# A change to a kernel

A Trainium2 kernel in Tile for eight cores. Each change is traced through the code before it is run; then its result is given, and at the end why.

## The inputs

From the reference program:

~~~python
kernel_name = 'mk_seq_preln_d1_jaxref_r4_37a244'
_drawn_inputs = setup_float32
def setup_float32(seed: int=0):
    np.random.seed(seed)
    _w = jnp.asarray
    def _L0_attn_setup():
        import jax, jax.numpy as jnp
        import numpy as np
        EPS = 1e-06
        def _feature_map(x):
            return jax.nn.elu(x) + 1.0
        key = jax.random.key(0)
        ks = jax.random.split(key, 4)
        B, L, C = (4, 2048, 256)
        s = 1.0 / np.sqrt(C)
        x = jax.random.normal(ks[0], (B, L, C), dtype=jnp.float32)
        Wq = jax.random.normal(ks[1], (C, C), dtype=jnp.float32) * s
        Wk = jax.random.normal(ks[2], (C, C), dtype=jnp.float32) * s
        Wv = jax.random.normal(ks[3], (C, C), dtype=jnp.float32) * s
        bq = jnp.zeros((C,), jnp.float32)
        bk = jnp.zeros((C,), jnp.float32)
        bv = jnp.zeros((C,), jnp.float32)
        return {'x': x, 'Wq': Wq, 'bq': bq, 'Wk': Wk, 'bk': bk, 'Wv': Wv, 'bv': bv}
    _L0_attn_in = _L0_attn_setup()
    def _L0_ffn_setup():
        import jax, jax.numpy as jnp
        import numpy as np
        D_MODEL = 256
        NUM_EXPERTS = 8
        HIDDEN = 1024
        TOP_K = 2
        key = jax.random.key(0)
        ks = jax.random.split(key, 6)
        x = jax.random.normal(ks[0], (2, 256, D_MODEL), dtype=jnp.float32)
        gate_w = jax.random.normal(ks[1], (NUM_EXPERTS, D_MODEL), dtype=jnp.float32) * (1.0 / np.sqrt(D_MODEL))
        w1 = jax.random.normal(ks[2], (NUM_EXPERTS, HIDDEN, D_MODEL), dtype=jnp.float32) * (1.0 / np.sqrt(D_MODEL))
        b1 = jax.random.normal(ks[3], (NUM_EXPERTS, HIDDEN), dtype=jnp.float32) * 0.01
        w2 = jax.random.normal(ks[4], (NUM_EXPERTS, D_MODEL, HIDDEN), dtype=jnp.float32) * (1.0 / np.sqrt(HIDDEN))
        b2 = jax.random.normal(ks[5], (NUM_EXPERTS, D_MODEL), dtype=jnp.float32) * 0.01
        return {'x': x, 'gate_w': gate_w, 'w1': w1, 'b1': b1, 'w2': w2, 'b2': b2}
    _L0_ffn_in = _L0_ffn_setup()
    _d = {'L0_attn_x': _L0_attn_in['x'], 'L0_attn_Wq': _L0_attn_in['Wq'], 'L0_attn_bq': _L0_attn_in['bq'], 'L0_attn_Wk': _L0_attn_in['Wk'], 'L0_attn_bk': _L0_attn_in['bk'], 'L0_attn_Wv': _L0_attn_in['Wv'], 'L0_attn_bv': _L0_attn_in['bv'], 'L0_ffn_gate_w': _L0_ffn_in['gate_w'], 'L0_ffn_w1': _L0_ffn_in['w1'], 'L0_ffn_b1': _L0_ffn_in['b1'], 'L0_ffn_w2': _L0_ffn_in['w2'], 'L0_ffn_b2': _L0_ffn_in['b2']}
    _x0 = _d['L0_attn_x']
    _d['L0_attn_x'] = jax.random.normal(jax.random.fold_in(jax.random.key(0), 1), (1, 4096, 256), dtype=_x0.dtype)
    del _x0
    return _d
def setup_float32(seed=0):
    import zlib
    import numpy as np
    out = dict(_drawn_inputs(seed))
    spreads = {'L0_attn_bq': (0.0, 0.8), 'L0_attn_bk': (0.0, 0.8), 'L0_attn_bv': (0.0, 0.1)}
    factors = {'L0_attn_Wq': 2.801, 'L0_ffn_b1': 8.0, 'L0_ffn_b2': 8.0}
    for name, (base, spread) in spreads.items():
        noise = np.random.default_rng([zlib.crc32(name.encode()), seed]).standard_normal(out[name].shape)
        drawn = base * np.exp(spread * noise) if base else spread * noise
        out[name] = jnp.asarray(drawn.astype(out[name].dtype))
    for name, factor in factors.items():
        out[name] = (out[name] * factor).astype(out[name].dtype)
    return out
def setup_inputs():
    return {k: jnp.asarray(v).astype(jnp.bfloat16) for k, v in setup_float32(0).items()}
~~~

## The kernel

This version passes the check below.

~~~python
import ml_dtypes
import numpy as np
from concourse import mybir
import concourse.bass as bass
from concourse.libnrt import PhysicalAddress, get_dma_mask_from_physical, logical_to_physical_core_id
BF = mybir.dt.bfloat16
F16 = mybir.dt.float16
F32 = mybir.dt.float32
I32 = mybir.dt.int32
U32 = mybir.dt.uint32
ACT = mybir.ActivationFunctionType
ALU = mybir.AluOpType
ET = mybir.EngineType
AX = mybir.AxisListType
G8 = [list(range(8))]
NE = 8
def input_shard_spec():
    c = ("core_a", "core_b", "hbm")
    return {
        "L0_attn_x": (None, c, None),
        "L0_ffn_w1": (c, None, None),
        "L0_ffn_b1": (c, None),
        "L0_ffn_w2": (c, None, None),
    }
def kernel(tc, ins, outs):
    nc = tc.nc
    x = ins["L0_attn_x"]
    out = outs[0]
    with (
        tc.sbuf_pool(name="cst", bufs=1) as cp,
        tc.sbuf_pool(name="ovl", bufs=1) as op,
        tc.psum_pool(name="gen", bufs=6) as gp,
        tc.psum_pool(name="acc", bufs=1) as qp,
    ):
        def bank(dt=F32):
            t = gp.tile([128, 512 if dt == F32 else 1024], dt, name="bank", tag="bank")
            return t
        top = [0]
        def early(name, shape, dt):
            n = 4 if dt == F32 else 2
            for d in shape[1:]:
                n *= d
            t = op.tile(shape, dt, name=name, offset=top[0])
            top[0] += (n + 31) // 32 * 32
            assert top[0] <= 32768
            return t
        RB = 65536
        RC = RB + 16384
        manual = tc.manual_schedule()
        manual.__enter__()
        xs = early("xs", [128, 4, 256], BF)
        wkv = early("wkv", [128, 2, 512], BF)
        w1s = op.tile([128, 8, 256], BF, name="w1s", offset=RB)
        wq = early("wq", [128, 2, 256], BF)
        rows = cp.tile([32, 128], BF, name="rows")
        b1r = early("b1r", [128, 1024], BF)
        w2s = op.tile([128, 2, 1024], BF, name="w2s", offset=RB + 4096)
        bkv = cp.tile([128, 512], BF, name="bkv")
        bqr = cp.tile([128, 256], BF, name="bqr")
        two = cp.tile([128, 128], BF, name="two")
        ones = cp.tile([128, 128], BF, name="ones")
        nc.vector.memset(ones[:], 1.0)
        nc.vector.memset(bkv[:], 0.0)
        nc.vector.memset(bkv[0:2, 0:256], 1.0)
        nc.vector.memset(b1r[:].bitcast(F32), 0.0)
        nc.gpsimd.memset(bqr[:], 0.0)
        nc.gpsimd.memset(bqr[0:2, :], 1.0)
        nc.vector.memset(two[:], 0.0)
        nc.vector.memset(two[0:2, :], 1.0)
        xv = x[0].rearrange("(p i) d -> p i d", p=128)
        w1v = ins["L0_ffn_w1"][0].rearrange("(n p) d -> p n d", p=128)
        for i in range(4):
            (nc.scalar if i == 3 else nc.sync).dma_start(out=xs[:, i, :], in_=xv[:, i, :])
        nc.scalar.preload_act_table_set("natural_log_exp_and_others")
        nc.scalar.dma_start(out=bkv[0:1, 0:256], in_=ins["L0_attn_bk"][:].unsqueeze(0))
        nc.scalar.dma_start(out=bkv[0:1, 256:512], in_=ins["L0_attn_bv"][:].unsqueeze(0))
        nc.sync.dma_start(out=wkv[:, :, 0:256], in_=ins["L0_attn_Wk"].rearrange("(k p) c -> p k c", p=128))
        nc.sync.dma_start(out=wkv[:, :, 256:512], in_=ins["L0_attn_Wv"].rearrange("(k p) c -> p k c", p=128))
        nc.sync.dma_start(out=w1s[:, 0:1, :], in_=w1v[:, 0:1, :])
        nc.sync.dma_start(out=b1r[0:1, :], in_=ins["L0_ffn_b1"][:, :])
        nc.sync.dma_start(out=w2s[:], in_=ins["L0_ffn_w2"][0].rearrange("(m p) h -> p m h", p=128))
        nc.sync.dma_start(out=wq[:], in_=ins["L0_attn_Wq"].rearrange("(k p) c -> p k c", p=128))
        nc.sync.dma_start(out=bqr[0:1, :], in_=ins["L0_attn_bq"][:].unsqueeze(0))
        nc.sync.dma_start(out=w1s[:, 1:8, :], in_=w1v[:, 1:8, :])
        nc.sync.dma_start(out=rows[16:32, :], in_=ins["L0_ffn_gate_w"].rearrange("e (j p) -> (e j) p", p=128))
        nc.sync.dma_start(out=rows[0:16, :], in_=ins["L0_ffn_b2"].rearrange("e (j p) -> (e j) p", p=128))
        one = ones[:]
        eps = cp.tile([128, 1], F32, name="eps")
        nc.vector.memset(eps[:], 1e-5)
        neg1 = cp.tile([128, 1], F32, name="neg1")
        nc.vector.memset(neg1[:], -1.0)
        dif = cp.tile([128, 128], F32, name="dif")
        nc.gpsimd.iota(dif[:], [[1, 128]], base=0, channel_multiplier=-1, allow_small_or_imprecise_dtypes=True)
        ident = cp.tile([128, 128], BF, name="ident")
        nc.vector.tensor_scalar(out=ident[:], in0=dif[:], scalar1=0.0, scalar2=None, op0=ALU.is_equal)
        nident = early("nident", [128, 128], BF)
        nc.vector.tensor_scalar(out=nident[:], in0=ident[:], scalar1=-1.0, scalar2=None, op0=ALU.mult)
        last = early("last", [128, 128], BF)
        nc.vector.memset(last[:], 0.0)
        nc.vector.memset(last[0:1, 127:128], 1.0)
        xn2 = [cp.tile([128, 256], BF, name=f"xn2_{i}") for i in range(4)]
        vaug = early("vaug", [128, 4, 8, 33], BF)
        epr = cp.tile([128, 8], BF, name="epr")
        hi = float(np.asarray(1e-6 / 128, dtype=ml_dtypes.bfloat16))
        nc.gpsimd.memset(epr[0:64, :], hi)
        nc.gpsimd.memset(epr[64:128, :], (1e-6 - 64 * hi) / 64)
        hdif = cp.tile([128, 4], F32, name="hdif")
        nc.gpsimd.iota(hdif[:], [[-32, 4]], base=0, channel_multiplier=1, allow_small_or_imprecise_dtypes=True)
        iota8 = cp.tile([128, 8], F32, name="iota8")
        nc.gpsimd.iota(iota8[:], [[1, 8]], base=0, channel_multiplier=0, allow_small_or_imprecise_dtypes=True)
        iota1 = cp.tile([128, 512], F16, name="iota1")
        nc.gpsimd.iota(iota1[:], [[1, 512]], base=1, channel_multiplier=0, allow_small_or_imprecise_dtypes=True)
        sid = cp.tile([128, 8], F32, name="sid")
        nc.gpsimd.iota(sid[:], [[128, 8]], base=0, channel_multiplier=1, allow_small_or_imprecise_dtypes=True)
        pm = [op.tile([128, 4, 512], BF, name=f"pm{e}", offset=32768 + 4096 * e) for e in range(NE)]
        def clear(*es):
            for e in es:
                nc.gpsimd.memset(pm[e][:].rearrange("p i c -> p (i c)").bitcast(F32), 0.0)
        clear(0, 1, 2, 3)
        pmx = cp.tile([128, 4, 1536], BF, name="pmx")
        cum = cp.tile([128, 9], F32, name="cum")
        nc.gpsimd.memset(cum[:, 0:1], 0.0)
        zer = cp.tile([128, 8], F32, name="zer")
        wte = cp.tile([128, 4, 10], BF, name="wte")
        nc.gpsimd.iota(wte[:, :, 8], [[0, 4]], base=1, channel_multiplier=1, allow_small_or_imprecise_dtypes=True)
        nc.gpsimd.iota(wte[:, :, 9], [[128, 4]], base=0, channel_multiplier=0, allow_small_or_imprecise_dtypes=True)
        nc.gpsimd.memset(zer[:], 0.0)
        for i in range(4):
            nc.gpsimd.memset(xn2[i][:, 255:256], 1.0)
        ypsum = [qp.tile([128, 512], F32, name=f"ypsum{m}") for m in range(2)]
        wide = ones[:].unsqueeze(1).to_broadcast([128, 4, 128])
        for u in range(7):
            nc.tensor.matmul(ypsum[u % 2][:].rearrange("p (a c) -> p a c", a=4), lhsT=one, rhs=wide, start=True, stop=True)
        def rstd(out, tmp, var):
            nc.scalar.activation(out=tmp, in_=var, func=ACT.Ln, bias=eps[:])
            nc.scalar.activation(out=out, in_=tmp, func=ACT.Exp, scale=-0.5)
        st = cp.tile([128, 4, 6], F32, name="st")
        mv = cp.tile([128, 4, 2], F32, name="mv")
        lnv = cp.tile([128, 4], F32, name="lnv")
        rs = cp.tile([128, 4], F32, name="rs")
        xn = early("xn", [128, 4, 256], BF)
        xnt = early("xnt", [128, 2, 512], BF)
        tbs = [bank(BF) for _ in range(2)]
        kps = [bank() for _ in range(2)]
        vps = [bank() for _ in range(2)]
        sqx = cp.tile([128, 256], F32, name="sqx")
        sx = cp.tile([128, 2], F32, name="sx")
        mx2 = cp.tile([128, 1], F32, name="mx2")
        for c, f in enumerate((ACT.Copy, ACT.Square)):
            nc.scalar.activation(out=sqx[:], in_=xs[:, 3, :], func=f, accum_out=sx[:, c:c + 1])
        for i in range(2):
            nc.vector.bn_stats(out=st[:, i, :], in_=xs[:, i, :])
        for i in range(2):
            nc.vector.bn_aggr(out=mv[:, i, :], in_=st[:, i, :])
        nc.vector.scalar_tensor_tensor(out=mx2[:], in0=sx[:, 0:1], scalar=1.0 / 65536.0, in1=sx[:, 0:1], op0=ALU.mult, op1=ALU.mult)
        nc.vector.bn_stats(out=st[:, 2, :], in_=xs[:, 2, :])
        nc.vector.scalar_tensor_tensor(out=mv[:, 3, 1:2], in0=sx[:, 1:2], scalar=1.0 / 256.0, in1=mx2[:], op0=ALU.mult, op1=ALU.subtract)
        nc.vector.bn_aggr(out=mv[:, 2, :], in_=st[:, 2, :])
        nc.vector.tensor_scalar(out=mv[:, 3, 0:1], in0=sx[:, 0:1], scalar1=1.0 / 256.0, scalar2=None, op0=ALU.mult)
        pieces = [(0, 1), (1, 2), (2, 4), (4, 6), (6, 8)]
        w1o = [op.tile([128, 2, hi - lo, 128], BF, name=f"w1o{lo}", offset=RB + 8192 + 512 * lo) for lo, hi in pieces]
        w2o = op.tile([128, 2048], BF, name="w2o", offset=RB + 12288)
        rstd(rs[:, 0:2], lnv[:, 0:2], mv[:, 0:2, 1])
        def bias(ts, b, c):
            nc.tensor.matmul(ts[b][:].rearrange("p (i c) -> p i c", i=2), lhsT=two[:], rhs=bkv[:, c:c + 256].unsqueeze(1).to_broadcast([128, 2, 256]), start=True, stop=False, skip_group_check=True)
        def project(ts, b, c):
            for u in range(2):
                for k in range(2):
                    nc.tensor.matmul(ts[b][:, u * 256:(u + 1) * 256], lhsT=xnt[:, k, b * 256 + u * 128:b * 256 + (u + 1) * 128], rhs=wkv[:, k, c:c + 256], start=False, stop=(k == 1), skip_group_check=True)
        def fold(ps, lo, n):
            v = ps.rearrange("p (k j t) -> p k j t", k=2, j=n)
            for j in range(n):
                nc.tensor.matmul(v[:, :, j, :], lhsT=w1s[:, lo + j, 255:256].to_broadcast([128, 128]), rhs=nident[:].unsqueeze(1).to_broadcast([128, 2, 128]), start=True, stop=False, skip_group_check=True)
                for k in range(2):
                    nc.tensor.matmul(v[:, k, j, :], lhsT=w1s[:, lo + j, k * 128:(k + 1) * 128], rhs=ident[:], start=False, stop=(k == 0), skip_group_check=True)
                nc.tensor.matmul(v[:, 1, j, :], lhsT=last[:], rhs=b1r[:, (lo + j) * 128:(lo + j + 1) * 128], start=False, stop=True, skip_group_check=True)
        def turn_xn(b):
            for u in range(2):
                for k in range(2):
                    nc.tensor.transpose(tbs[b][:, k * 256 + u * 128:k * 256 + u * 128 + 128], xn[:, 2 * b + u, k * 128:(k + 1) * 128], ident[:])
        bias(kps, 0, 0)
        bias(kps, 1, 0)
        rstd(rs[:, 2:4], lnv[:, 2:4], mv[:, 2:4, 1])
        ex = [early(f"ex{b}", [128, 512], BF) for b in range(2)]
        kf = early("kf", [128, 4, 256], BF)
        for i in range(4):
            nc.vector.tensor_scalar(out=xn[:, i, :], in0=xs[:, i, :], scalar1=mv[:, i, 0:1], scalar2=rs[:, i:i + 1], op0=ALU.subtract, op1=ALU.mult)
        for k in range(2):
            nc.tensor.transpose(tbs[0][:, k * 128:(k + 1) * 128], xn[:, 0, k * 128:(k + 1) * 128], ident[:])
        for k in range(2):
            nc.tensor.matmul(ypsum[1][:, k * 128:(k + 1) * 128], lhsT=xn[:, 1, k * 128:(k + 1) * 128], rhs=ident[:], start=True, stop=True)
        bias(vps, 0, 256)
        turn_xn(1)
        for u, src in enumerate((tbs[0], ypsum[1])):
            nc.scalar.activation(out=xnt[:, :, u * 128:(u + 1) * 128], in_=src[:, 0:256].rearrange("p (k t) -> p k t", k=2), func=ACT.Copy)
        nc.vector.tensor_copy(out=xnt[:, :, 256:512], in_=tbs[1][:, 0:512].rearrange("p (k t) -> p k t", k=2))
        project(kps, 0, 0)
        bias(vps, 1, 256)
        project(kps, 1, 0)
        upper = cp.tile([128, 128], BF, name="upper")
        nc.vector.tensor_scalar(out=upper[:], in0=dif[:], scalar1=0.0, scalar2=None, op0=ALU.is_gt)
        nc.vector.memset(vaug[:, :, :, 32:33], 1.0)
        hge = cp.tile([128, 4], F32, name="hge")
        nc.vector.tensor_scalar(out=hge[:], in0=hdif[:], scalar1=0.0, scalar2=None, op0=ALU.is_ge)
        hmask = cp.tile([128, 4], F32, name="hmask")
        nc.vector.scalar_tensor_tensor(out=hmask[:], in0=hdif[:], scalar=32.0, in1=hge[:], op0=ALU.is_lt, op1=ALU.mult)
        kvg = early("kvg", [128, 8, 66], F32)
        w1g = [cp.tile([128, 8, 256 * (hi - lo)], BF, name=f"w1g{lo}") for lo, hi in pieces]
        w2g = [cp.tile([128, 8, 512], BF, name=f"w2g{b}") for b in range(4)]
        coll = tc.collective(replica_groups=G8, shared_outs=[kvg[:], *[w[:] for w in w1g + w2g]], sems=10)
        cc = coll.__enter__()
        incs = {}
        def send(n, dst, src):
            incs[n] = (cc.sems[n], cc.remote_dma_broadcast_einops(dst, src, remote_sem=cc.sems[n], repeat="R p f -> S p R f"), dst)
        def recv(n):
            sem, inc, dst = incs[n]
            cc.wait_inc(sem, inc, acquire=[dst])
        fold(ypsum[0][:, 0:256], 0, 1)
        for b in range(2):
            project(vps, b, 256)
        for b in range(2):
            nc.scalar.activation(out=ex[b][:], in_=kps[b][:], func=ACT.Exp, bias=neg1[:])
            nc.vector.scalar_tensor_tensor(out=kf[:, 2 * b:2 * b + 2, :].rearrange("p i c -> p (i c)"), in0=ex[b][:], scalar=1.0, in1=kps[b][:], op0=ALU.min, op1=ALU.max)
            if b == 0:
                nc.vector.tensor_copy(out=w1o[0][:].rearrange("p k j t -> p (k j t)"), in_=ypsum[0][:, 0:256])
        send(1, w1g[0][:], w1o[0][:].rearrange("p k j t -> p (k j t)"))
        clear(4, 5)
        for b in range(2):
            nc.scalar.activation(out=vaug[:, 2 * b:2 * b + 2, :, 0:32], in_=vps[b][:].rearrange("p (i h c) -> p i h c", i=2, h=8), func=ACT.Copy)
        qf = [early(f"qf{h}", [128, 512], BF) for h in range(2)]
        exq = [early(f"exq{hh}", [128, 512], BF) for hh in range(2)]
        qps = []
        def query(hh):
            ps = bank()
            qps.append(ps)
            nc.tensor.matmul(ps[:].rearrange("p (a c) -> p a c", a=4), lhsT=bqr[:, hh * 128:(hh + 1) * 128], rhs=wide, start=True, stop=False)
            for k in range(2):
                nc.tensor.matmul(ps[:], lhsT=wq[:, k, hh * 128:(hh + 1) * 128], rhs=xnt[:, k, :], start=False, stop=(k == 1))
            nc.scalar.activation(out=exq[hh][:], in_=ps[:], func=ACT.Exp, bias=neg1[:])
        query(0)
        kvp = ypsum[1]
        for i in range(4):
            for hh in range(2):
                nc.tensor.matmul(kvp[:, hh * 256:hh * 256 + 132], lhsT=kf[:, i, hh * 128:(hh + 1) * 128], rhs=vaug[:, i, 4 * hh:4 * hh + 4, :].rearrange("p h c -> p (h c)"), start=(i == 0 and hh == 0), stop=(i == 3), skip_group_check=True)
        query(1)
        kvc = cp.tile([128, 2, 33], F32, name="kvc")
        kvv = kvp[:].rearrange("p (h c) -> p h c", h=2)
        for b in range(4):
            nc.vector.tensor_copy(out=kvc[32 * b:32 * b + 32, :, :], in_=kvv[32 * b:32 * b + 32, :, 33 * b:33 * b + 33])
        send(0, kvg[:], kvc[:].rearrange("p h c -> p (h c)"))
        def turn_w1(q, copy):
            lo, hi = pieces[q]
            n = hi - lo
            ps = bank()
            fold(ps[:, 0:256 * n], lo, n)
            flat = w1o[q][:].rearrange("p k j t -> p (k j t)")
            copy(flat, ps[:, 0:256 * n])
            return lambda: send(1 + q, w1g[q][:], flat)
        def act_copy(out, in_):
            nc.scalar.activation(out=out, in_=in_, func=ACT.Copy)
        def dve_copy(out, in_):
            nc.vector.tensor_copy(out=out, in_=in_)
        nc.vector.scalar_tensor_tensor(out=qf[0][:], in0=exq[0][:], scalar=1.0, in1=qps[0][:], op0=ALU.min, op1=ALU.max)
        rps = bank(BF)
        nc.tensor.transpose(rps[:, 0:32], rows[:], ident[0:32, 0:32])
        smf = cp.tile([128, 16], F32, name="smf")
        gt = cp.tile([128, 2, 8], BF, name="gt")
        nc.vector.tensor_copy(out=gt[:], in_=rps[:, 16:32].rearrange("p (e k) -> p k e", k=2))
        turn_w1(1, act_copy)()
        nc.scalar.activation(out=smf[:], in_=rps[:, 0:16], func=ACT.Copy)
        turn_w1(2, act_copy)()
        nc.vector.scalar_tensor_tensor(out=qf[1][:], in0=exq[1][:], scalar=1.0, in1=qps[1][:], op0=ALU.min, op1=ALU.max)
        sgp = bank()
        for k in range(2):
            nc.tensor.matmul(sgp[:, 0:8], lhsT=one, rhs=gt[:, k, :], start=(k == 0), stop=(k == 1))
        sgn = cp.tile([128, 8], F32, name="sgn")
        gc = cp.tile([128, 2, 8], F32, name="gc")
        gs = cp.tile([128, 2, 2, 8], BF, name="gs")
        nc.scalar.activation(out=sgn[:], in_=sgp[:, 0:8], func=ACT.Copy, scale=-1.0 / 256.0)
        turn_w1(3, act_copy)()
        nc.gpsimd.tensor_tensor(out=gc[:], in0=gt[:], in1=sgn[:].unsqueeze(1).to_broadcast([128, 2, 8]), op=ALU.add)
        nc.gpsimd.tensor_copy(out=gs[:, 0, :, :], in_=gc[:])
        nc.gpsimd.tensor_tensor(out=gs[:, 1, :, :], in0=gc[:], in1=gs[:, 0, :, :], op=ALU.subtract)
        def turn_w2(q, n):
            ps = bank(BF)
            for j in range(n):
                for m in range(2):
                    c = j * 256 + m * 128
                    nc.tensor.transpose(ps[:, c:c + 128], w2s[:, m, (2 * q + j) * 128:(2 * q + j + 1) * 128], ident[:])
            return ps[:, 0:256 * n]
        tb = bank(BF)
        for i in range(4):
            for k in range(2):
                nc.tensor.transpose(tb[:, k * 512 + i * 128:k * 512 + i * 128 + 128], xs[:, i, k * 128:(k + 1) * 128], ident[:])
        xt = early("xt", [128, 2, 512], BF)
        act_copy(xt[:].rearrange("p k t -> p (k t)"), tb[:])
        aps = [bank() for _ in range(4)]
        for ps in aps:
            nc.tensor.matmul(ps[:, 0:264].rearrange("p (h c) -> p h c", c=33)[:, :, 32], lhsT=one, rhs=epr[:], start=True, stop=False, skip_group_check=True)
        recv(0)
        gps = ypsum
        kvs = cp.tile([128, 66], F32, name="kvs")
        nc.vector.tensor_reduce(out=kvs[:], in_=kvg[:].rearrange("p r c -> p c r"), axis=AX.X, op=ALU.add)
        bd = cp.tile([128, 2, 4, 33], BF, name="bd")
        nc.vector.tensor_tensor(
            out=bd[:],
            in0=kvs[:].rearrange("p (h c) -> p h c", h=2).unsqueeze(2).to_broadcast([128, 2, 4, 33]),
            in1=hmask[:].unsqueeze(1).unsqueeze(3).to_broadcast([128, 2, 4, 33]),
            op=ALU.mult,
        )
        attn = early("attn", [128, 4, 256], BF)
        x1 = cp.tile([128, 4, 256], F32, name="x1")
        rden = cp.tile([128, 4, 8], F32, name="rden")
        at = early("at", [128, 2, 512], BF)
        st2 = cp.tile([128, 4, 6], F32, name="st2")
        mv2 = cp.tile([128, 4, 2], F32, name="mv2")
        mx = cp.tile([128, 4, 8], F32, name="mx")
        ix = cp.tile([128, 4, 8], U32, name="ix")
        def attend(i):
            for hh in range(2):
                nc.tensor.matmul(aps[i][:, hh * 132:(hh + 1) * 132], lhsT=qf[hh][:, i * 128:(i + 1) * 128], rhs=bd[:, hh, :, :].rearrange("p b c -> p (b c)"), start=False, stop=True, skip_group_check=True)
        sums = cp.tile([128, 2, 2], F32, name="sums")
        def invert(i):
            den = aps[i][:, 0:264].rearrange("p (h c) -> p h c", c=33)[:, :, 32]
            if i < 2:
                nc.vector.reciprocal(out=rden[:, i, :], in_=den)
            else:
                nc.scalar.activation(out=rden[:, i, :], in_=den, func=ACT.Ln)
        def normal(i):
            pv = aps[i][:, 0:264].rearrange("p (h c) -> p h c", c=33)
            nc.vector.tensor_tensor(out=attn[:, i, :].rearrange("p (h c) -> p h c", c=32), in0=pv[:, :, 0:32], in1=rden[:, i, :].unsqueeze(2).to_broadcast([128, 8, 32]), op=ALU.mult)
            if i == 3:
                nc.vector.bn_stats(out=st2[:, 0, :], in_=x1[:, 0, :])
            eng = nc.vector if i == 3 else nc.gpsimd
            if i == 3:
                eng.scalar_tensor_tensor(out=x1[:, i, :], in0=xs[:, i, :], scalar=1.0, in1=attn[:, i, :], op0=ALU.mult, op1=ALU.add, accum_out=sums[:, 0, i - 2:i - 1])
            else:
                eng.tensor_tensor(out=x1[:, i, :], in0=xs[:, i, :], in1=attn[:, i, :], op=ALU.add)
        def stats2(i):
            nc.vector.bn_stats(out=st2[:, i, :], in_=x1[:, i, :])
            nc.vector.bn_aggr(out=mv2[:, i, :], in_=st2[:, i, :])
        sq = cp.tile([128, 256], F32, name="sq")
        m2 = cp.tile([128, 2], F32, name="m2")
        def sums2(i):
            if i == 2:
                nc.scalar.activation(out=sq[:], in_=x1[:, i, :], func=ACT.Copy, accum_out=sums[:, 0, i - 2:i - 1])
            nc.scalar.activation(out=sq[:], in_=x1[:, i, :], func=ACT.Square, accum_out=sums[:, 1, i - 2:i - 1])
        def gate(i):
            tb = bank(BF)
            for k in range(2):
                nc.tensor.transpose(tb[:, k * 128:k * 128 + 128], attn[:, i, k * 128:(k + 1) * 128], ident[:])
            nc.scalar.activation(out=at[:, :, i * 128:(i + 1) * 128], in_=tb[:, 0:256].rearrange("p (k t) -> p k t", k=2), func=ACT.Copy)
        def gate1(i):
            for k in range(2):
                for c in range(2):
                    nc.tensor.matmul(gps[i // 2][:, (i % 2) * 8:(i % 2) * 8 + 8], lhsT=at[:, k, i * 128:(i + 1) * 128], rhs=gs[:, c, k, :], start=False, stop=(k == 1 and c == 1), skip_group_check=True)
        def top2(b):
            for u in range(2):
                nc.vector.max(out=mx[:, 2 * b + u, :], in_=gps[b][:, u * 8:(u + 1) * 8])
            for u in range(2):
                nc.vector.max_index(out=ix[:, 2 * b + u, :], in_max=mx[:, 2 * b + u, :], in_values=gps[b][:, u * 8:(u + 1) * 8])
        for i in range(4):
            attend(i)
        def gate0():
            for i in range(4):
                for k in range(2):
                    for c in range(2):
                        nc.tensor.matmul(gps[i // 2][:, (i % 2) * 8:(i % 2 + 1) * 8], lhsT=xt[:, k, i * 128:(i + 1) * 128], rhs=gs[:, c, k, :], start=(i % 2 == 0 and k == 0 and c == 0), stop=False, skip_group_check=True)
        scratch = bank()
        def fill(n):
            for _ in range(n):
                nc.tensor.matmul(scratch[:].rearrange("p (a c) -> p a c", a=4), lhsT=one, rhs=wide, start=True, stop=True)
        for i in range(4):
            invert(i)
        nc.scalar.activation(out=rden[:, 2:4, :], in_=rden[:, 2:4, :], func=ACT.Exp, scale=-1.0)
        for i in range(4):
            normal(i)
        clear(6, 7)
        nc.gpsimd.memset(pmx[:, 0:2, 0:1024].bitcast(F32), 0.0)
        gate0()
        gate(0)
        gate(1)
        gate(2)
        gate1(0)
        gate(3)
        gate1(1)
        fill(1)
        gate1(2)
        gate1(3)
        sums2(3)
        sums2(2)
        nc.vector.bn_aggr(out=mv2[:, 0, :], in_=st2[:, 0, :])
        top2(0)
        top2(1)
        sel = cp.tile([128, 4, 2, 8], BF, name="sel")
        nc.vector.tensor_tensor(out=sel[:], in0=iota8[:].unsqueeze(1).unsqueeze(1).to_broadcast([128, 4, 2, 8]), in1=ix[:, :, 0:2].unsqueeze(3).to_broadcast([128, 4, 2, 8]), op=ALU.is_equal)
        ss = cp.tile([128, 4, 8], BF, name="ss")
        nc.vector.tensor_tensor(out=ss[:], in0=sel[:, :, 0, :], in1=sel[:, :, 1, :], op=ALU.add)
        turn_w1(4, act_copy)()
        rk = bank()
        for u in range(2):
            nc.tensor.matmul(rk[:, 0:32].rearrange("p (i e) -> p i e", e=8), lhsT=upper[:], rhs=sel[:, :, u, :], start=(u == 0), stop=False, skip_group_check=True)
        for i in range(4):
            hi = 8 - i
            for u in range(2):
                nc.tensor.matmul(rk[:, (i + 1) * 8:hi * 8].rearrange("p (i e) -> p i e", e=8), lhsT=one, rhs=sel[:, i:i + 1, u, :].to_broadcast([128, hi - 1 - i, 8]), start=False, stop=(i == 3 and u == 1), skip_group_check=True)
        t1 = turn_w2(0, 4)
        t2 = turn_w2(2, 4)
        scratch = bank()
        fill(2)
        rsel = cp.tile([128, 4, 8], F32, name="rsel")
        nc.vector.bn_stats(out=st2[:, 1, :], in_=x1[:, 1, :])
        nc.vector.scalar_tensor_tensor(out=rsel[:], in0=rk[:, 0:32].rearrange("p (i e) -> p i e", e=8), scalar=1.0, in1=ss[:], op0=ALU.add, op1=ALU.mult)
        nc.vector.bn_aggr(out=mv2[:, 1, :], in_=st2[:, 1, :])
        dl = cp.tile([128, 4], F32, name="dl")
        lnv2 = cp.tile([128, 4], F32, name="lnv2")
        rs2 = cp.tile([128, 4], F32, name="rs2")
        nc.vector.scalar_tensor_tensor(out=m2[:], in0=sums[:, 0, :], scalar=1.0 / 65536.0, in1=sums[:, 0, :], op0=ALU.mult, op1=ALU.mult)
        nc.vector.tensor_scalar(out=mv2[:, 2:4, 0], in0=sums[:, 0, :], scalar1=1.0 / 256.0, scalar2=None, op0=ALU.mult)
        nc.vector.scalar_tensor_tensor(out=mv2[:, 2:4, 1], in0=sums[:, 1, :], scalar=1.0 / 256.0, in1=m2[:], op0=ALU.mult, op1=ALU.subtract)
        nc.vector.tensor_tensor_scan(out=cum[:, 1:9], data0=rk[:, 32:40], data1=zer[:], initial=0.0, op0=ALU.add, op1=ALU.add)
        cnt = cp.tile([128, 40], I32, name="cnt")
        nc.vector.tensor_scalar(out=cnt[:, 0:32], in0=rk[:, 32:64], scalar1=1.0, scalar2=None, op0=ALU.max)
        nc.vector.tensor_copy(out=cnt[:, 32:40], in_=cum[:, 0:8])
        rstd(rs2[:], lnv2[:], mv2[:, :, 1])
        nmr = cp.tile([128, 4], F32, name="nmr")
        dls = cp.tile([128, 4], F32, name="dls")
        e21 = cp.tile([128, 4], F32, name="e21")
        def onehot0(i):
            w = 128 * (i + 1)
            nc.vector.tensor_scalar(out=pm[0][:, i, 0:w], in0=iota1[:, 0:w], scalar1=rsel[:, i, 0:1], scalar2=None, op0=ALU.is_equal)
        onehot0(0)
        onehot0(1)
        nc.vector.scalar_tensor_tensor(out=nmr[:], in0=mv2[:, :, 0], scalar=-1.0, in1=rs2[:], op0=ALU.mult, op1=ALU.mult)
        for i in range(2):
            nc.scalar.activation(out=xn2[i][:, 0:255], in_=x1[:, i, 0:255], func=ACT.Identity, bias=nmr[:, i:i + 1], scale=rs2[:, i:i + 1])
        act_copy(w2o[:, 0:512], t1[:, 0:512])
        onehot0(2)
        onehot0(3)
        for i in (2, 3):
            nc.vector.tensor_scalar(out=xn2[i][:, 0:255], in0=x1[:, i, 0:255], scalar1=mv2[:, i, 0:1], scalar2=rs2[:, i:i + 1], op0=ALU.subtract, op1=ALU.mult)
        engs = (ET.PE, ET.Activation, ET.DVE)
        eng = {ET.PE: nc.tensor, ET.Activation: nc.scalar, ET.DVE: nc.vector}
        why = "counts are sums of 512 zeros and ones"
        sr = {}
        _, ns = nc.values_load_multi_w_load_instructions(cnt[0:1, 0:24], engines=engs, min_val=1, max_val=512, skip_runtime_bounds_check_because=why)
        for en in engs:
            for g in range(2 if en == ET.Activation else 4):
                for e in range(4 * g, 4 * g + 4):
                    sr[en, e] = eng[en].shape_register(e)
                eng[en].move_shape([sr[en, e] for e in range(4 * g, 4 * g + 4)], [[(1, ns[e + 8 * (e > 7)])] for e in range(4 * g, 4 * g + 4)])
        _, offr = nc.values_load_multi_w_load_instructions(cnt[0:1, 32:40], engines=(ET.Activation, ET.DVE, ET.Pool), min_val=0, max_val=1024, skip_runtime_bounds_check_because=why)
        def pe(ap, e):
            return ap.shape_from_register(sr[ET.PE, e])
        def ac(ap, e):
            return ap.shape_from_register(sr[ET.Activation, e])
        def dv(ap, e):
            return ap.shape_from_register(sr[ET.DVE, e])
        for q in range(5):
            recv(1 + q)
        def onehot(e):
            for i in range(4 if e else 0):
                u = e if i > 1 else 8 + e
                nc.vector.tensor_scalar(out=dv(pm[e][:, i, :], u), in0=dv(iota1[:], u), scalar1=rsel[:, i, e:e + 1], scalar2=None, op0=ALU.is_equal)
            nc.gpsimd.tensor_copy(out=pmx[:, 0:2, bass.ds(offr[e], 256)], in_=pm[e][:, 0:2, 0:256])
            nc.gpsimd.tensor_copy(out=pmx[:, 2:4, bass.ds(offr[e], 512)], in_=pm[e][:, 2:4, :])
        xg = cp.tile([128, 2, NE, 512], BF, name="xg")
        hs = [op.tile([128, 8, 512], BF, name=f"h{e}", offset=8192 * e if e < 6 else RC + 8192 * (e - 6)) for e in range(NE)]
        def gather(e):
            for m in range(2):
                ps = ypsum[m]
                for i, u in ((3, e), (2, 24 + e), (1, 8 + e), (0, 16 + e)) if e > 1 else ((2, e), (3, e), (1, 8 + e), (0, 8 + e)):
                    nc.tensor.matmul(pe(ps[:], u), lhsT=xn2[i][:, m * 128:(m + 1) * 128], rhs=pe(pm[e][:, i, :], u), start=(i == (3 if e > 1 else 2)), stop=(i == 0), skip_group_check=True)
                nc.scalar.activation(out=ac(xg[:, m, e, :], e), in_=ac(ps[:], e), func=ACT.Copy)
        def levels(*us):
            for u in us:
                sr[ET.PE, u] = nc.tensor.shape_register(u)
            nc.tensor.move_shape([sr[ET.PE, u] for u in us], [[(1, ns1[u - 16] if u < 24 else ns[u - 16])] for u in us])
        def layer1(e):
            h = hs[e]
            for j in range(8):
                if j == 3 and e == 0:
                    gather(1)
                    levels(18, 19, 20, 21)
                if j == 6 and e == 0:
                    gather(2)
                if (e, j) in ((1, 2), (2, 2)):
                    q = e + 1
                    act_copy(w2o[:, q * 512:(q + 1) * 512], t2[:, (q % 2) * 512:(q % 2 + 1) * 512])
                    send(6 + q, w2g[q][:], w2o[:, q * 512:(q + 1) * 512])
                ps = bank()
                for k in range(2):
                    q = (0, 1, 2, 2, 3, 3, 4, 4)[j]
                    lo, hi = pieces[q]
                    c = (k * (hi - lo) + j - lo) * 128
                    nc.tensor.matmul(pe(ps[:], e), lhsT=w1g[q][:, e, c:c + 128], rhs=pe(xg[:, k, e, :], e), start=(k == 0), stop=(k == 1))
                if j in ((0, 1, 3, 5, 7) if e < 6 else (0, 2, 4, 6)):
                    nc.scalar.activation(out=ac(h[:, j, :], e), in_=ac(ps[:], e), func=ACT.Relu)
                else:
                    nc.vector.tensor_scalar(out=dv(h[:, j, :], e), in0=dv(ps[:], e), scalar1=0.0, scalar2=None, op0=ALU.max)
        wt = cp.tile([128, 4, 2], F32, name="wt")
        dn = cp.tile([128, 4], F32, name="dn")
        wa = cp.tile([128, 2, 4, 8], F32, name="wa")
        ge = cp.tile([128, 2, 8, 8], F32, name="ge")
        own = cp.tile([128, 8, 8], F32, name="own")
        def weigh():
            nc.vector.tensor_tensor(out=dl[:], in0=mx[:, :, 1], in1=mx[:, :, 0], op=ALU.subtract)
            nc.vector.tensor_tensor(out=dls[:], in0=dl[:], in1=rs2[:], op=ALU.mult)
            nc.scalar.activation(out=e21[:], in_=dls[:], func=ACT.Exp)
            for c in range(2):
                nc.vector.tensor_tensor(out=ge[:, c, :, :], in0=sid[:].unsqueeze(2).to_broadcast([128, 8, 8]), in1=cum[:, c:c + 8].unsqueeze(1).to_broadcast([128, 8, 8]), op=ALU.is_ge)
        def weigh2():
            nc.vector.tensor_scalar(out=dn[:], in0=e21[:], scalar1=1.0, scalar2=None, op0=ALU.add)
            nc.vector.reciprocal(out=wt[:, :, 0], in_=dn[:])
            nc.vector.tensor_tensor(out=wt[:, :, 1], in0=e21[:], in1=wt[:, :, 0], op=ALU.mult)
        def weigh3():
            for c in range(2):
                nc.vector.tensor_tensor(out=wa[:, c, :, :], in0=sel[:, :, c, :], in1=wt[:, :, c:c + 1].to_broadcast([128, 4, 8]), op=ALU.mult)
            nc.vector.tensor_tensor(out=wte[:, :, 0:8], in0=wa[:, 0, :, :], in1=wa[:, 1, :, :], op=ALU.add)
            nc.vector.tensor_tensor(out=own[:], in0=ge[:, 0, :, :], in1=ge[:, 1, :, :], op=ALU.subtract)
        onehot(0)
        levels(26, 27, 28, 29)
        levels(30, 31)
        gather(0)
        _, ns1 = nc.values_load_multi_w_load_instructions(cnt[0:1, 24:32], engines=(ET.PE,), min_val=1, max_val=512, skip_runtime_bounds_check_because=why)
        send(6, w2g[0][:], w2o[:, 0:512])
        onehot(1)
        dve_copy(w2o[:, 512:1024], t1[:, 512:1024])
        send(7, w2g[1][:], w2o[:, 512:1024])
        for e in range(NE):
            if e + 2 < NE:
                onehot(e + 2)
            layer1(e)
            if e in (1, 2, 3):
                (weigh, weigh2, weigh3)[e - 1]()
            if 2 < e + 2 < NE:
                gather(e + 2)
            if e == 0:
                levels(22, 23)
        for q in range(6, 9):
            recv(q)
        ys = [op.tile([128, 1536], BF, name=f"ys{m}", offset=RB + 8192 + 3072 * m) for m in range(2)]
        pwt = op.tile([128, 8, 512], BF, name="pwt", offset=RB)
        wsl = cp.tile([128, 8], F32, name="wsl")
        tid = cp.tile([128, 8], F32, name="tid")
        wsm = cp.tile([128, 8, 8], F32, name="wsm")
        yb = [ypsum, [bank(), bank()]]
        nc.scalar.activation(out=yb[1][0][:].rearrange("p (a c) -> p a c", a=4), in_=wide, func=ACT.Copy)
        nc.vector.memset(yb[1][1][:], 0.0)
        groups = [(0, 1, 4), (0, 4, 8), (1, 1, 8), (2, 1, 8), (3, 1, 8)]
        every = [op.tile([128, hi - lo, 256], BF, name=f"every{g}", offset=8192 * (i + 1) + 512 * (lo - 1)) for g, (i, lo, hi) in enumerate(groups)]
        wps = bank()
        order = [1, 2, 3, 4, 5, 6, 7, 0]
        def second(n, m, j):
            e = order[n]
            b = j // 2
            c = (j % 2) * 256 + m * 128
            nc.tensor.matmul(pe(yb[n % 2][m][:], e), lhsT=w2g[b][:, e, c:c + 128], rhs=pe(hs[e][:, j, :], e), start=(j == 0), stop=(j == 7))
        for j0, j1 in ((0, 6), (6, 8)):
            for m in range(2):
                for j in range(j0, j1):
                    second(0, m, j)
            if not j0:
                for j in range(6):
                    second(1, 0, j)
                recv(9)
                coll.__exit__(None, None, None)
        for n, e in enumerate(order):
            for m in range(2):
                for j in range(8 if n == 0 else 6 if n == 1 and m == 0 else 0, 8):
                    second(n, m, j)
                    js = range(4 * j - 24, 4 * j - 20) if n == 1 and m == 0 else (j,)
                    for u in js if n in (1, 2) else ():
                        t, i = divmod((n - 1) * 16 + m * 8 + u, 4)
                        nc.tensor.matmul(wps[:, t * 10:t * 10 + 10], lhsT=pmx[:, i, t * 128:(t + 1) * 128], rhs=wte[:, i, :], start=(t == 0 and i == 0), stop=(i == 3), skip_group_check=True)
                b = smf[:, e * 2 + m:e * 2 + m + 1]
                dst = ys[m][:, bass.ds(offr[e], 512)] if e else dv(ys[m][:, 0:512], 0)
                src = yb[n % 2][m][:] if e else dv(yb[n % 2][m][:], 0)
                if m == 0 or n in (3, 4):
                    if not e:
                        dst, src = ac(ys[m][:, 0:512], 0), ac(yb[n % 2][m][:], 0)
                    nc.scalar.activation(out=dst, in_=src, func=ACT.Identity, bias=b)
                else:
                    nc.vector.tensor_scalar(out=dst, in0=src, scalar1=b, scalar2=None, op0=ALU.add)
            if n == 2:
                pw = wps[:, 0:80].rearrange("p (s e) -> p s e", e=10)
                nc.vector.tensor_reduce(out=tid[:], in_=pw[:, :, 8:10], axis=AX.X, op=ALU.add)
                nc.vector.tensor_tensor(out=wsm[:], in0=pw[:, :, 0:8], in1=own[:], op=ALU.mult)
                nc.vector.tensor_reduce(out=wsl[:], in_=wsm[:], axis=AX.X, op=ALU.add)
            for q in {2: (6, 7, 0, 1), 3: (2, 3), 4: (4, 5)}.get(n, ()):
                (nc.gpsimd if q > 5 else nc.vector).tensor_scalar(out=pwt[:, q, :], in0=iota1[:], scalar1=tid[:, q:q + 1], scalar2=wsl[:, q:q + 1], op0=ALU.is_equal, op1=ALU.mult)
        yn = op.tile([128, 2, 8, 128], BF, name="yn", offset=40960)
        for g in (1, 0):
            for m in range(2):
                ps = bank(BF)
                for u in range(4):
                    nc.tensor.transpose(ps[:, u * 128:(u + 1) * 128], ys[m][:, (4 * g + u) * 128:(4 * g + u + 1) * 128], ident[:])
                (dve_copy if m == g else act_copy)(yn[:, m, 4 * g:4 * g + 4, :], ps[:, 0:512].rearrange("p (s t) -> p s t", s=4))
        slots = (4, 5, 6, 7, 0, 1, 2, 3)
        res = [cp.tile([128, 256], BF, name=f"res{i}") for i in range(4)]
        for m in range(2):
            for s in slots:
                nc.tensor.matmul(ypsum[m][:, 0:128], lhsT=pwt[:, s, 0:128], rhs=yn[:, m, s, :], start=(s == 4), stop=(s == 3))
            nc.vector.tensor_tensor(out=res[0][:, m * 128:(m + 1) * 128], in0=x1[:, 0, m * 128:(m + 1) * 128], in1=ypsum[m][:, 0:128], op=ALU.add)
        ob = [None] + [bank() for _ in range(3)]
        for i in range(1, 4):
            for s in slots:
                nc.tensor.matmul(ob[i][:, 0:256].rearrange("p (m d) -> p m d", m=2), lhsT=pwt[:, s, i * 128:(i + 1) * 128], rhs=yn[:, :, s, :], start=(s == 4), stop=(s == 3))
            nc.vector.tensor_tensor(out=res[i][:], in0=x1[:, i, :], in1=ob[i][:, 0:256], op=ALU.add)
        manual.__exit__(None, None, None)
        def home(arm):
            lg, node = arm.logical, arm.node_id_4
            to = logical_to_physical_core_id(lg - lg % 8, node, trn_type="TRN2")
            return lg % 8, PhysicalAddress.from_phys(to, node_id=node), to
        def mask(lg, node):
            a = logical_to_physical_core_id(lg, node, trn_type="TRN2")
            b = logical_to_physical_core_id(lg - lg % 8, node, trn_type="TRN2")
            return get_dma_mask_from_physical(a, b)
        with tc.collective(replica_groups=G8, shared_outs=[w[:] for w in every], sems=len(groups)) as cc:
            ov = out[0].rearrange("(r p i) d -> p r i d", r=8, p=128)
            for arm in tc.SwitchCoreId([ET.Pool, ET.SP], n=512):
                r, pa, to = home(arm)
                if r:
                    for g, (i, lo, hi) in enumerate(groups):
                        if lo <= r < hi:
                            cc.remote_dma(every[g][:, r - lo, :], res[i][:], remote_sem=cc.sems[g], pid=pa.pnc, routing_id=pa.rid, dma_engine_mask=mask(arm.logical, arm.node_id_4))
                else:
                    cc.wait_entry_barrier(synchronizes=[w[:] for w in every])
                    for g, (i, lo, hi) in enumerate(groups):
                        total = sum(mask(arm.logical + q, arm.node_id_4).bit_count() for q in range(lo, hi))
                        cc.wait_inc(cc.sems[g], total, acquire=[every[g][:]])
                    nc.sync.dma_start(out=ov[:, 0, 0, :], in_=res[0][:])
                    nc.sync.dma_start(out=ov[:, 0, 1, :], in_=res[1][:])
                    for g, (i, lo, hi) in enumerate(groups):
                        nc.sync.dma_start(out=ov[:, lo:hi, i, :], in_=every[g][:])
                        if 0 < g < 3:
                            nc.sync.dma_start(out=ov[:, 0, g + 1, :], in_=res[g + 1][:])
~~~

## The check

Each version is built for the chip and then run in the instruction-level simulator with its race detector on. The run must end, and the outputs must be finite and agree with the reference within bounds. A version can fail by a data race, a semaphore race, a deadlock, NaN or inf, wrong values, a read of memory that it has not written, or a refusal by the build. The simulator fills memory that was never written with NaN and refuses most reads of bytes that still belong to an earlier tile. Tile gives a tile its slot at its first write; tiles of one tag take their slots in the order in which the code first writes them, while other ready work may be reordered; a deadlock over slots is found when the kernel is built.

## Change 1, to the kernel above

~~~diff
--- before.py
+++ after.py
@@ -261,12 +261,12 @@
         def dve_copy(out, in_):
             nc.vector.tensor_copy(out=out, in_=in_)
         nc.vector.scalar_tensor_tensor(out=qf[0][:], in0=exq[0][:], scalar=1.0, in1=qps[0][:], op0=ALU.min, op1=ALU.max)
+        turn_w1(1, dve_copy)()
         rps = bank(BF)
         nc.tensor.transpose(rps[:, 0:32], rows[:], ident[0:32, 0:32])
         smf = cp.tile([128, 16], F32, name="smf")
         gt = cp.tile([128, 2, 8], BF, name="gt")
-        nc.vector.tensor_copy(out=gt[:], in_=rps[:, 16:32].rearrange("p (e k) -> p k e", k=2))
-        turn_w1(1, act_copy)()
+        nc.scalar.activation(out=gt[:], in_=rps[:, 16:32].rearrange("p (e k) -> p k e", k=2), func=ACT.Copy)
         nc.scalar.activation(out=smf[:], in_=rps[:, 0:16], func=ACT.Copy)
         turn_w1(2, act_copy)()
         nc.vector.scalar_tensor_tensor(out=qf[1][:], in0=exq[1][:], scalar=1.0, in1=qps[1][:], op0=ALU.min, op1=ALU.max)
@@ -561,15 +561,16 @@
                 for j in range(j0, j1):
                     second(0, m, j)
             if not j0:
-                for j in range(6):
-                    second(1, 0, j)
+                for m in range(2):
+                    for j in range(6):
+                        second(1, m, j)
                 recv(9)
                 coll.__exit__(None, None, None)
         for n, e in enumerate(order):
             for m in range(2):
-                for j in range(8 if n == 0 else 6 if n == 1 and m == 0 else 0, 8):
+                for j in range((8, 6, 0)[min(n, 2)], 8):
                     second(n, m, j)
-                    js = range(4 * j - 24, 4 * j - 20) if n == 1 and m == 0 else (j,)
+                    js = range(4 * j - 24, 4 * j - 20) if n == 1 else (j,)
                     for u in js if n in (1, 2) else ():
                         t, i = divmod((n - 1) * 16 + m * 8 + u, 4)
                         nc.tensor.matmul(wps[:, t * 10:t * 10 + 10], lhsT=pmx[:, i, t * 128:(t + 1) * 128], rhs=wte[:, i, :], start=(t == 0 and i == 0), stop=(i == 3), skip_group_check=True)
~~~

### Trace

1. The diff, in order.
 - Hunk 1a: `turn_w1(1, dve_copy)()` now comes before `rps = bank(BF)`. It touches tag "bank", `w1s[:, 1]`, `w1o[1]` and semaphore 2, and the evacuating copy moves from Activation to Vector.
 - Hunk 1b: `gt` is now written by `nc.scalar.activation` with Copy instead of a Vector copy.
 - Hunk 2a: the early products of `second(1, ...)` now cover m = 0 and 1 for j = 0..5, ahead of `recv(9)`. They touch `yb[1][1]`.
 - Hunk 2b: the start of the j range becomes `(8, 6, 0)[min(n, 2)]`.
 - Hunk 2c: `js` takes four values per j for both m when n == 1. It touches `wps`.

2. Bank order for hunk 1a. First writes under tag "bank" run: `tbs` 1–2, `kps` 3–4, `vps` 5–6, `query(0)` 7, `query(1)` 8. The old order then had `rps` as 9 and piece 1 as 10; the new order swaps them. With six slots, number 9 follows `kps[0]` and number 10 follows `kps[1]`. Does either wait on something later in the text? The last readers of `kps[b]` are the Exp into `ex[b]` and the `scalar_tensor_tensor` into `kf`, both written before `send(1, ...)`. No later instruction is needed.

3. The following tiles: `turn_w1(2)` is 11, `sgp` 12, `turn_w1(3)` 13, `tb` 14, `aps` 15–18. Six places before numbers 15 and 16 stand 9 and 10. Under the new order the readers of 9 and 10 are the Vector copy of piece 1, and the reads into `gt` and `smf`. All of these are issued before `aps` is written. The count of banks is the same, so every later tile keeps its position.

4. Could the engines form a cycle here? PE order is `query(1)`, fold of piece 1, transpose of `rows`. Vector order is `qf[0]`, copy of piece 1, then `qf[1]`. Activation order is the Exp of `query(1)`, `gt`, `smf`, copy of piece 2. The Vector copy waits for the fold, and the fold waits for step 2's reads and the loads of `w1s[:, 1:8, :]` and `b1r`. None of these waits on Vector's later work. The loads were queued on sync long before, with `rows` queued after `w1s`.

5. Is `fold` for (1, 2) complete before its copy? With n = 1 its view is [128, 2, 1, 128] over 256 fp32 columns. The bias product covers both halves with start=True, and the others accumulate. `dve_copy(flat, ps[:, 0:256])` gives 256 values into `w1o[1]`, whose shape [128, 2, 1, 128] also holds 256. An fp32 PSUM read with a bf16 SBUF write is legal on Vector.

6. Order of sends: `send(1)`, `send(0)`, then piece 1 as `send(2)`, then 3. The lambda's `send(1 + q)` with q = 1 gives 2, as before. Each has its own `cc.sems[n]`, so no increment can meet a wait meant for another. `recv(2)` still comes after `incs[2]` is set.

7. The `gt` operand: `rps[:, 16:32]` viewed as p k e is [128, 2, 8], element step 2, bf16. The Trainium skill (PSUM) allows ScalarE to read any dtype at a multiple of its element size, and the restriction on narrow dtypes concerns writes. The output is SBUF bf16. The transpose writes columns 0..31 from all of `rows`, so 16..31 are written. The readers of `gt` are the `sgp` matmuls on PE and the `gc` and `gs` work on Pool, both later in the text and tied through the tile. `gt` and `smf` now share one engine, so that bank sees no Activation/Vector pair.

8. Hunk 2a, operands. With n = 1, e = 2; for m = 1, j = 0..5: b = 0, 0, 1, 1, 2, 2 and c = 128 or 384. The reads are `w2g[0]`, `w2g[1]`, `w2g[2]`. These were acquired by `for q in range(6, 9): recv(q)`, which stands above. `w2g[3]`, which `recv(9)` acquires, is read only at j = 6, 7. `hs[2]` was completed by `layer1(2)`.

9. Is `yb[1][1]` initialised before the earlier matmul? `nc.vector.memset(yb[1][1][:], 0.0)` precedes the loop in text, and the matmul writing the same tile must wait for it. That matters because the evacuation reads all 512 columns while the shaped product writes only the count. j = 0 has start=True and overwrites its columns, so the memset value survives only beyond the count, finite as before.

10. Open accumulation groups at `recv(9)`: `ypsum[0]`, `ypsum[1]`, `yb[1][0]`, `yb[1][1]`, each with j = 0..5 done. The Trainium skill says a first matmul clears written bits over its whole 2 KiB bank. These are four separate bank tiles, so no start clears another group's bits.

11. Then the j = 6, 7 pass finishes n = 0 for both m. In the main loop n = 0 has range(8, 8), empty, and evacuates. n = 1, m = 0 runs 6, 7; m = 1 now also runs 6, 7, completing the earlier 0..5 with stop at 7. n = 2 to n = 7 run 0..7. No product is missed or doubled: n = 1 gets 6 + 2 for each m.

12. `wps` indices. n = 1, m = 0: j = 6 gives u 0..3, j = 7 gives 4..7, so flat numbers 0..7. m = 1: the same u plus 8 gives 8..15. n = 2: m = 0 gives 16..23, m = 1 gives 24..31. All 32 (t, i) pairs appear once and in order, with the only start at t = 0, i = 0. Every later t finds cleared bits in disjoint columns, overwrites at i = 0 and accumulates through i = 3. The readers at `if n == 2` follow both m trips.

13. Could the hoist deadlock with `recv(9)`? Its peers' `send(9)` comes from `layer1(2)`, before this point on every core. The added products wait only on received weights, `hs[2]` and the memset. The memset needs its slot's `layer1` readers, which are also earlier. `yb[1]` is next overwritten at n = 3, after both n = 1 evacuations in the text.

14. Weighing: the riskiest new access is the early write of `yb[1][1]` with reads of `w2g[0..2]`. It is closed by the preceding `memset` and by `recv(6..8)`. The bank swap needs only earlier readers, and the loop counts add up. No fault was found, so the forecast is a pass.

Verdict before the run: it passes the check (chance of passing: 94 in 100).

### Result

The version passed the check.

## Why change 1 passed

A near version read memory that it had not written, or went out of bounds:

~~~text
concourse.bass_interp.WorkerFailure: Worker process crashed during simulation: 1 (exit code 1), 2 (exit code 1), 3 (exit code 1), 4 (exit code 1), 5 (exit code 1), 7 (exit code 1), 8 (exit code 1)
Worker 1 raised RuntimeError: Attempt to read data for psum tensor bank_1152 (id: 97) accessed memory that's potentially conflicting with
- bank_1118 (line 36, id: 91)
(The other workers' errors are in this exception's `raised`, and on stderr.)
~~~

From that version to this one:

~~~diff
--- before.py
+++ after.py
@@ -571,5 +571,5 @@
                 for j in range((8, 6, 0)[min(n, 2)], 8):
                     second(n, m, j)
-                    js = range(4 * j - 24, 4 * j - 20) if n == 1 and m == 0 else (j,)
+                    js = range(4 * j - 24, 4 * j - 20) if n == 1 else (j,)
                     for u in js if n in (1, 2) else ():
                         t, i = divmod((n - 1) * 16 + m * 8 + u, 4)
~~~

Starting n = 1, m = 1 at j = 6 also shrinks the loop that carries the `wps` products. In the kernel before the change that pass ran j = 0..7 with `(j,)`, so u = 0..7. Now only j = 6 and 7 remain, and `range(4 * j - 24, 4 * j - 20) if n == 1` gives u = 0..3 and 4..7. Adding 8 makes flat numbers 8..15, so t = 2 and t = 3 get all four i.

The near version keeps `if n == 1 and m == 0`. There m = 1 yields only u = 6 and 7, flat 14 and 15, which is t = 3 with i = 2 and 3. All of t = 2, columns 20..29 of `wps`, goes unwritten, yet `pw = wps[:, 0:80]` is reduced over every t. Those bytes still belong to the slot's earlier tile. The message names `bank_1152` reading data that conflicts with `bank_1118`. The reading tile is `wps`: this line alone separates the versions, and it only decides which products are written into `wps`. The rule, from the check's own statement, is that most reads of bytes that still belong to an earlier tile are refused.

The other new access, early products into `yb[1][1]`, follows its `memset` in the text. Of the received weights it reads only `w2g[0]` to `w2g[2]`, acquired by `recv(6)` to `recv(8)`.

On a chip. No chip run of this version is shown, and a pass in the simulator leaves that open.

The trace in hindsight. The forecast was right, and step 12 decided it by counting all 32 (t, i) pairs.

Step 2 is false: "`tbs` 1–2, `kps` 3–4, `vps` 5–6" follows the `bank()` calls. By first writes the order is `kps[0]`, `kps[1]`, `tbs[0]`, `vps[0]`, `tbs[1]`, `vps[1]`. So the count of six places does not give "number 9 follows `kps[0]` and number 10 follows `kps[1]`": six places earlier stand `tbs[0]` and `vps[0]`. Their readers, the copies into `xnt` and `vaug`, are also earlier in the text, so the conclusion stands.

Step 5 misnames a product. The one with start=True over both halves multiplies column 255 of `w1s` by `nident`; the bias product, from `b1r`, comes last, accumulates and covers only `v[:, 1, j, :]`. Step 7 counts `gs` among the readers of `gt`, but on Pool only `gc` reads it, and `gs` is made from `gc`. Neither slip changes the outcome.

The pass settles the doubts over the bank swap and the hoist in the simulator.

To carry over. When part of a loop is moved out, recount every other statement that used the same loop index, and check that a whole-tile read later still finds each column written.
